# A change to a kernel

A Trainium2 kernel in Tile for eight cores. Each change is traced through the code before it is run; then its result is given, and at the end why.

## The inputs

From the reference program:

~~~python
kernel_name = 'mk_flamingo_gated_d1_seqx_r8_948102'
~~~

The reference program's inputs, by name, type and shape, before any split over the cores:

~~~text
x: bfloat16 [16, 256, 128]
ctx_1024: bfloat16 [16, 1601, 128]
g_xattn: bfloat16 [1]
g_ffn: bfloat16 [1]
L0_xattn_Wq: bfloat16 [16, 128, 8]
L0_xattn_Wk: bfloat16 [16, 128, 8]
L0_xattn_Wv: bfloat16 [16, 128, 8]
L0_xattn_Wo: bfloat16 [128, 128]
L0_ffn_router_w: bfloat16 [8, 128]
L0_ffn_w1: bfloat16 [8, 512, 128]
L0_ffn_b1: bfloat16 [8, 512]
L0_ffn_w2: bfloat16 [8, 128, 512]
L0_ffn_b2: bfloat16 [8, 128]
~~~

## The kernel

This version passes the check below.

~~~python
import concourse.bass as bass
import concourse.tile as tile
from concourse import mybir
from concourse.masks import make_identity
F32 = mybir.dt.float32
BF = mybir.dt.bfloat16
I32 = mybir.dt.int32
U32 = mybir.dt.uint32
A = mybir.AluOpType
AF = mybir.ActivationFunctionType
AX = mybir.AxisListType
M = 1601
MT = 12
LIMIT = 64.0
def input_shard_spec():
    c = ("core_a", "core_b", "hbm")
    return {"x": (c, None, None), "ctx_1024": (c, None, None)}
def kernel(tc, ins, outs):
    nc = tc.nc
    x, ctx, out = ins["x"], ins["ctx_1024"], outs[0]
    from contextlib import ExitStack
    with ExitStack() as es:
        P = es.enter_context(tc.sbuf_pool(name="const", bufs=1))
        W = es.enter_context(tc.sbuf_pool(name="work", bufs=2))
        PP = es.enter_context(tc.sbuf_pool(name="probs", bufs=5))
        PS = es.enter_context(tc.psum_pool(name="ps", bufs=2))
        PO = es.enter_context(tc.psum_pool(name="po", bufs=1))
        def S_tile(dt=F32):
            return PS.tile([128, 3, 512 if dt == F32 else 1024], dt, name="S", tag="S")
        def m_tile(dt=F32):
            return PO.tile([128, 512 if dt == F32 else 1024], dt, name="m", tag="m")
        xs = P.tile([128, 4, 128], BF, name="xs")
        wn = P.tile([48, 128, 8], BF, name="wn")
        cs = [P.tile([128, MT, 128], BF, name=f"cs{b}") for b in range(2)]
        ctl = [P.tile([65, 128], BF, name=f"ctl{b}") for b in range(2)]
        def ctx_view(b):
            return ctx[b, 0:1536, :].rearrange("(p t) d -> p t d", t=MT)
        xv = x.rearrange("b (p i) d -> p b i d", p=128)
        xsv = xs[:].rearrange("p (b i) d -> p b i d", b=2)
        nc.sync.dma_start(out=xsv, in_=xv)
        nc.scalar.dma_start(out=wn[0:16], in_=ins["L0_xattn_Wq"][:, :, :])
        nc.sync.dma_start(out=cs[0][:, 0:4, :], in_=ctx_view(0)[:, 0:4, :])
        nc.scalar.dma_start(out=wn[16:32], in_=ins["L0_xattn_Wk"][:, :, :])
        nc.scalar.dma_start(out=wn[32:48], in_=ins["L0_xattn_Wv"][:, :, :])
        nc.sync.dma_start(out=cs[0][:, 4:12, :], in_=ctx_view(0)[:, 4:12, :])
        nc.sync.dma_start(out=ctl[0][:], in_=ctx[0, 1536:1601, :])
        nc.sync.dma_start(out=cs[1][:], in_=ctx_view(1))
        nc.sync.dma_start(out=ctl[1][:], in_=ctx[1, 1536:1601, :])
        won = P.tile([128, 128], BF, name="won")
        nc.sync.dma_start(out=won[:], in_=ins["L0_xattn_Wo"][:, :])
        rwn = P.tile([8, 128], BF, name="rwn")
        nc.sync.dma_start(out=rwn[:], in_=ins["L0_ffn_router_w"][:, :])
        b1n = P.tile([32, 128], BF, name="b1n")
        nc.sync.dma_start(out=b1n[:], in_=ins["L0_ffn_b1"].rearrange("e (t p) -> (e t) p", p=128))
        b2n = P.tile([8, 128], BF, name="b2n")
        nc.sync.dma_start(out=b2n[:], in_=ins["L0_ffn_b2"][:, :])
        gg = P.tile([128, 2], BF, name="gg")
        nc.sync.dma_start(out=gg[:, 0:1], in_=ins["g_xattn"][None, :].to_broadcast((128, 1)))
        nc.sync.dma_start(out=gg[:, 1:2], in_=ins["g_ffn"][None, :].to_broadcast((128, 1)))
        w1n = P.tile([128, 32, 128], BF, name="w1n")
        nc.sync.dma_start(out=w1n[:], in_=ins["L0_ffn_w1"].rearrange("e (t p) c -> p (e t) c", p=128))
        w2n = P.tile([128, 8, 512], BF, name="w2n")
        nc.sync.dma_start(out=w2n[:], in_=ins["L0_ffn_w2"].rearrange("e c h -> c e h"))
        ident = P.tile([128, 128], BF, name="ident")
        make_identity(nc, ident[:])
        epsc = P.tile([128, 4], F32, name="epsc")
        nc.gpsimd.memset(epsc[:], -0.5)
        ec = P.tile([128, 8], F32, name="ec")
        nc.gpsimd.memset(ec[:], 2.718281828459045)
        m16 = P.tile([128, 16], BF, name="m16")
        nc.gpsimd.memset(m16[:], 1.0)
        nc.gpsimd.affine_select(m16[:], m16[:], compare_op=A.is_ge, fill=0.0, base=0, pattern=[[-8, 16]], channel_multiplier=1)
        nc.gpsimd.affine_select(m16[:], m16[:], compare_op=A.is_ge, fill=0.0, base=7, pattern=[[8, 16]], channel_multiplier=-1)
        m4 = P.tile([128, 4], BF, name="m4")
        with nc.allow_low_precision(reason="0/1 sums"):
            nc.vector.tensor_reduce(m4[:], m16[:].rearrange("p (r h) -> p h r", r=4), AX.X, A.add)
        im = P.tile([64, 16], BF, name="im")
        nc.gpsimd.tensor_copy(im[0:32, :], ident[0:32, 0:16])
        nc.gpsimd.tensor_copy(im[32:64, :], ident[32:64, 32:48])
        on16 = P.tile([16, 128], BF, name="on16")
        nc.gpsimd.memset(on16[:], 1.0)
        it8 = P.tile([128, 8], F32, name="it8")
        nc.gpsimd.iota(it8[:], pattern=[[1, 8]], base=0, channel_multiplier=0, allow_small_or_imprecise_dtypes=True)
        tg = P.tile([128, 2], F32, name="tg")
        VF = [P.tile([128, MT, 16, 9], BF, name=f"VF{b}") for b in range(2)]
        VA = [P.tile([128, 16, 9], BF, name=f"VA{b}") for b in range(2)]
        VB = [P.tile([128, 16, 9], BF, name=f"VB{b}") for b in range(2)]
        Vl = P.tile([64, 16, 9], BF, name="Vl")
        for b in range(2):
            nc.gpsimd.memset(VF[b][:, :, :, 8], 1.0)
            nc.gpsimd.memset(VA[b][:], 0.0)
            nc.gpsimd.memset(VB[b][:], 0.0)
            nc.gpsimd.memset(VA[b][0:64, :, 8], 1.0)
            nc.gpsimd.memset(VB[b][64:128, :, 8], 1.0)
        nc.gpsimd.tensor_copy(Vl[:, :, 8], im[:])
        kl = [P.tile([128, 32], BF, name=f"kl{b}") for b in range(2)]
        for b in range(2):
            nc.gpsimd.memset(kl[b][:], 0.0)
        wt = P.tile([128, 3, 16, 8], BF, name="wt")
        wps = m_tile(BF)
        for e in range(8):
            nc.tensor.transpose(wps[:, e * 48 : (e + 1) * 48], wn[:, :, e], ident[0:48, 0:48])
        for i in range(3):
            nc.vector.tensor_copy(
                wt[:, i], wps[:, 0:384].rearrange("p (e w h) -> p w h e", e=8, w=3)[:, i]
            )
        wq, wk, wv = (wt[:, i].rearrange("p h e -> p (h e)") for i in range(3))
        def layernorm(src, dst, n):
            st = W.tile([128, n, 6], F32, name="st", tag="st")
            mv = W.tile([128, n, 2], F32, name="mv", tag="mv")
            rs = W.tile([128, n], F32, name="rs", tag="rs")
            for i in range(n):
                nc.vector.bn_stats(st[:, i], src[:, i])
            for i in range(n):
                nc.vector.bn_aggr(mv[:, i], st[:, i])
            nc.gpsimd.tensor_scalar(rs[:], mv[:, :, 1], 1e-5, 0.0, A.add, A.add)
            nc.gpsimd.tensor_tensor(rs[:], rs[:], epsc[:, 0:n], A.pow)
            for i in range(n):
                nc.vector.tensor_scalar(dst[:, i], src[:, i], mv[:, i, 0:1], rs[:, i : i + 1], A.subtract, A.mult)
        xn = P.tile([128, 4, 128], BF, name="xn")
        xnT = P.tile([128, 512], BF, name="xnT")
        qT = P.tile([128, 512], BF, name="qT")
        qb = [P.tile([128, 4, 128], BF, name=f"qb{u}") for u in range(4)]
        def q_proj(b, mk):
            layernorm(xs[:, 2 * b : 2 * b + 2], xn[:, 2 * b : 2 * b + 2], 2)
            yield
            t = mk(BF)
            for i in range(2):
                nc.tensor.transpose(t[:, i * 128 : (i + 1) * 128], xn[:, 2 * b + i], ident[:])
            s = slice(256 * b, 256 * b + 256)
            nc.vector.tensor_copy(xnT[:, s], t[:, 0:256])
            yield
            t = mk(F32)
            nc.tensor.matmul(t[:, 0:256], lhsT=wq, rhs=xnT[:, s], start=True, stop=True)
            nc.vector.tensor_copy(qT[:, s], t[:, 0:256])
            yield
            for i in range(2):
                u = 2 * b + i
                nc.vector.tensor_tensor(
                    qb[u][:],
                    qT[:, u * 128 : (u + 1) * 128].unsqueeze(1).to_broadcast((128, 4, 128)),
                    m4[:].unsqueeze(2).to_broadcast((128, 4, 128)),
                    A.mult,
                )
                yield
        ctxT = [P.tile([128, M], BF, name=f"ctxT{b}") for b in range(2)]
        kT = [P.tile([128, M], BF, name=f"kT{b}") for b in range(2)]
        def kv_chunk(b, t0, n, mk, cp):
            t = mk(BF)
            s = slice(128 * t0, 128 * (t0 + n))
            for i in range(n):
                nc.tensor.transpose(t[:, i * 128 : (i + 1) * 128], cs[b][:, t0 + i], ident[:])
            cp(ctxT[b][:, s], t[:, 0 : 128 * n])
            yield
            t = mk(F32)
            nc.tensor.matmul(t[:, 0 : 128 * n], lhsT=wk, rhs=ctxT[b][:, s], start=True, stop=True)
            cp(kT[b][:, s], t[:, 0 : 128 * n])
            yield
            t = mk(F32)
            for i in range(n):
                nc.tensor.matmul(
                    t[:, i * 128 : (i + 1) * 128], lhsT=ctxT[b][:, 128 * (t0 + i) : 128 * (t0 + i + 1)], rhs=wv,
                    start=True, stop=True,
                )
            for i in range(0, n, 2):
                nc.vector.tensor_copy(
                    VF[b][:, t0 + i : t0 + i + 2, :, 0:8],
                    t[:, i * 128 : i * 128 + 256].rearrange("p (t h e) -> p t h e", t=2, h=16),
                )
            yield
        def kv_tail(b, mk):
            t = mk(BF)
            nc.tensor.transpose(t[:, 0:65], ctl[b][:], ident[0:65, 0:65])
            nc.vector.tensor_copy(ctxT[b][:, 1536:1601], t[:, 0:65])
            yield
            t = mk(F32)
            nc.tensor.matmul(t[:, 0:65], lhsT=wk, rhs=ctxT[b][:, 1536:1601], start=True, stop=True)
            nc.vector.tensor_copy(kT[b][:, 1536:1601], t[:, 0:65])
            nc.vector.tensor_tensor(
                kl[b][:, 0:16], m16[:], kT[b][:, 1600:1601].to_broadcast((128, 16)), A.mult
            )
            yield
            t = mk(F32)
            for o in (0, 64):
                nc.tensor.matmul(
                    t[o : o + 64, 0:128], lhsT=ctxT[b][:, 1536:1600], rhs=wv, start=True, stop=True
                )
            nc.vector.tensor_copy(VA[b][0:64, :, 0:8], t[0:64, 0:128].rearrange("p (h e) -> p h e", h=16))
            nc.vector.tensor_copy(VB[b][64:128, :, 0:8], t[64:128, 0:128].rearrange("p (h e) -> p h e", h=16))
            yield
            cr = W.tile([128, 32], BF, name="cr", tag="cr")
            nc.vector.tensor_copy(cr[:], ctxT[b][:, 1600:1601].to_broadcast((128, 32)))
            t = mk(F32)
            r = slice(32 * b, 32 * b + 32)
            nc.tensor.matmul(t[r, 0:128], lhsT=cr[:], rhs=wv, start=True, stop=True)
            nc.vector.tensor_tensor(
                Vl[r, :, 0:8],
                t[r, 0:128].rearrange("p (h e) -> p h e", h=16),
                im[r, :].unsqueeze(2).to_broadcast((32, 16, 8)),
                A.mult,
            )
            yield
        woT = P.tile([128, 128], BF, name="woT")
        rwT = P.tile([128, 8], BF, name="rwT")
        w1T = P.tile([128, 32, 128], BF, name="w1T")
        w2T = P.tile([128, 32, 128], BF, name="w2T")
        bd = P.tile([128, 32], F32, name="bd")
        def small_weights():
            nc.scalar.activation(tg[:], gg[:], AF.Tanh)
            t = m_tile(BF)
            nc.tensor.transpose(t[:, 0:128], won[:], ident[:])
            nc.tensor.transpose(t[:, 128:136], rwn[:], ident[0:8, 0:8])
            nc.tensor.transpose(t[:, 136:168], b1n[:], ident[0:32, 0:32])
            nc.vector.tensor_copy(woT[:], t[:, 0:128])
            nc.vector.tensor_copy(rwT[:], t[:, 128:136])
            nc.vector.tensor_copy(bd[:], t[:, 136:168])
            yield
        def ffn_weights():
            sw = P.tile([128, 32], F32, name="sw")
            for j in range(8):
                s = slice(4 * j, 4 * j + 4)
                nc.vector.tensor_reduce(sw[:, s], w1n[:, s], AX.X, A.add)
                nc.gpsimd.tensor_tensor(sw[:, s], bd[:, s], sw[:, s], A.subtract)
                nc.gpsimd.tensor_scalar(sw[:, s], sw[:, s], 1.0 / 128, 0.0, A.mult, A.add)
                nc.gpsimd.tensor_tensor(
                    w1n[:, s], w1n[:, s], sw[:, s].unsqueeze(2).to_broadcast((128, 4, 128)), A.add
                )
                t = m_tile(BF)
                for i in range(4):
                    nc.tensor.transpose(t[:, i * 128 : (i + 1) * 128], w2n[:, j, i * 128 : (i + 1) * 128], ident[:])
                nc.vector.tensor_copy(w2T[:, s], t[:, 0:512])
                yield
            for j in range(8):
                s = slice(4 * j, 4 * j + 4)
                t = m_tile(BF)
                for i in range(4):
                    nc.tensor.transpose(t[:, i * 128 : (i + 1) * 128], w1n[:, 4 * j + i], ident[:])
                nc.vector.tensor_copy(w1T[:, s], t[:, 0:512])
                yield
        flag = P.tile([1, 1], I32, name="flag")
        def bound():
            mx = P.tile([16, 10], F32, name="bmx")
            sq = P.tile([128, 512], BF, name="bsq")
            def one(src, n, col):
                nc.gpsimd.tensor_tensor(sq[:, 0:n], src, src, A.mult)
                t = m_tile(F32)
                nc.tensor.matmul(t[0:16, 0:n], lhsT=m16[:], rhs=sq[:, 0:n], start=True, stop=True)
                nc.vector.tensor_reduce(mx[:, col : col + 1], t[0:16, 0:n], AX.X, A.max)
            one(qT[:], 512, 0)
            yield
            for b in range(2):
                for c in range(4):
                    n = 512 if c < 3 else 65
                    one(kT[b][:, 512 * c : 512 * c + n], n, 1 + 4 * b + c)
                    yield
            km = P.tile([16, 2], F32, name="bkm")
            nc.vector.tensor_reduce(km[:, 0:1], mx[:, 1:9], AX.X, A.max)
            nc.vector.tensor_tensor(km[:, 1:2], km[:, 0:1], mx[:, 0:1], A.mult)
            ok = P.tile([16, 2], BF, name="bok")
            nc.vector.memset(ok[:, 1:2], 1.0)
            nc.vector.tensor_scalar(ok[:, 0:1], km[:, 1:2], (8.0 * LIMIT) ** 2, None, A.is_le)
            yield
            t = m_tile(F32)
            nc.tensor.matmul(t[0:1, 0:1], lhsT=ok[:, 0:1], rhs=ok[:, 1:2], start=True, stop=True)
            nc.vector.tensor_scalar(flag[:], t[0:1, 0:1], 16.0, None, A.is_lt)
            yield
        Osb = [P.tile([128, 16, 9], F32, name=f"Osb{u}") for u in range(4)]
        def bank_list():
            L = []
            for b in range(2):
                ua, ub = 2 * b, 2 * b + 1
                full = lambda u: [("f", u, kt, rg) for kt in range(MT) for rg in range(4)]
                tail = [("t", b, None, rg) for rg in range(4)]
                L += full(ua) + tail + full(ub)
            return L
        def attention(nm=None, bg=None):
            st = {}
            L = bank_list()
            groups = [L[i : i + 3] for i in range(0, len(L), 3)]
            left = {u: 12 * 4 + 5 for u in range(4)}
            p1 = P.tile([64, 256], BF, name="p1", tag="p1")
            tails = {}
            Sg = {}
            def scores(g):
                S = S_tile()
                Sg[g] = S
                for j, (k, u, kt, rg) in enumerate(groups[g]):
                    r = slice(32 * rg, 32 * rg + 32)
                    if k == "f":
                        parts = [(u, 0, 128, kT[u // 2][r, kt * 128 : (kt + 1) * 128])]
                    else:
                        parts = [(2 * u + i, 64 * i, 64, kT[u][r, 1536:1600]) for i in range(2)]
                    for uu, o, n, lhs in parts:
                        nc.tensor.matmul(
                            S[o : o + n, j, :], lhsT=lhs, rhs=qb[uu][r].rearrange("p h q -> p (h q)"),
                            start=True, stop=nm is None, skip_group_check=nm is not None,
                        )
                        if nm is not None:
                            nc.tensor.matmul(
                                S[o : o + n, j, :], lhsT=on16[:, 0:n],
                                rhs=nm[uu][0][:, 4 * rg : 4 * rg + 4].rearrange("p h q -> p (h q)"),
                                start=False, stop=True, skip_group_check=True,
                            )
            def leftover():
                t = m_tile(F32)
                for b in range(2):
                    r = slice(32 * b, 32 * b + 32)
                    nc.tensor.matmul(
                        t[r, 0:256], lhsT=kl[b][:], rhs=qT[:, 256 * b : 256 * b + 256],
                        start=True, stop=nm is None, skip_group_check=nm is not None,
                    )
                    if nm is not None:
                        for i in range(2):
                            nc.tensor.matmul(
                                t[r, 128 * i : 128 * i + 128], lhsT=ident[0:16, 0:32], rhs=nm[2 * b + i][1][:],
                                start=False, stop=True, skip_group_check=True,
                            )
                nc.scalar.activation(p1[:], t[0:64, 0:256], AF.Exp, scale=0.125)
            def pv(u, lhs, rhs, c0, c1):
                if u not in st:
                    st[u] = PO.tile([128, 144], F32, name="O", tag="O")
                    start = True
                else:
                    start = False
                nc.tensor.matmul(st[u][:, c0:c1], lhsT=lhs, rhs=rhs, start=start, stop=True, skip_group_check=True)
            def done(u, n=1):
                left[u] -= n
                if left[u] == 0:
                    nc.vector.tensor_copy(Osb[u][:].rearrange("p h e -> p (h e)"), st[u][:])
                    return True
                return False
            def pv_tail(u):
                b = u // 2
                VV = (VA, VB)[u % 2][b]
                for rg in range(4):
                    Pt, j = tails[(b, rg)]
                    for h in range(4):
                        hh = 4 * rg + h
                        pv(u, Pt[:, j, h * 128 : (h + 1) * 128], VV[:, hh, :], hh * 9, hh * 9 + 9)
                    done(u)
                r = slice(32 * b, 32 * b + 32)
                q0 = 128 * (u % 2)
                pv(u, p1[r, q0 : q0 + 128], Vl[r].rearrange("p h e -> p (h e)"), 0, 144)
                return done(u)
            scores(0)
            scores(1)
            for g in range(len(groups)):
                nb = len(groups[g])
                keep = any(k[0] == "t" for k in groups[g])
                if keep:
                    Pt = P.tile([128, 3, 512], BF, name=f"Pt{g}", tag=f"Pt{g}")
                else:
                    Pt = PP.tile([128, 3, 512], BF, name="Pt", tag="Pt")
                nc.scalar.activation(
                    Pt[:, 0:nb].rearrange("p a b -> p (a b)"), Sg[g][:, 0:nb].rearrange("p a b -> p (a b)"), AF.Exp, scale=0.125
                )
                del Sg[g]
                if g + 2 < len(groups):
                    scores(g + 2)
                if g == 12:
                    leftover()
                for j, (k, u, kt, rg) in enumerate(groups[g]):
                    if k == "t":
                        tails[(u, rg)] = (Pt, j)
                        if rg == 3:
                            if pv_tail(2 * u):
                                yield 2 * u
                        continue
                    if u % 2 == 1 and kt == 0 and rg == 0:
                        pv_tail(u)
                    for h in range(4):
                        hh = 4 * rg + h
                        pv(u, Pt[:, j, h * 128 : (h + 1) * 128], VF[u // 2][:, kt, hh, :], hh * 9, hh * 9 + 9)
                    if done(u):
                        yield u
                yield None
        x1 = P.tile([128, 4, 128], F32, name="x1")
        xn2 = P.tile([128, 4, 128], BF, name="xn2")
        xn2T = P.tile([128, 4, 128], BF, name="xn2T")
        xp1 = P.tile([128, 512], BF, name="xp1")
        cw = P.tile([128, 4, 8], F32, name="cw")
        def post(u):
            rl = W.tile([128, 16], F32, name="rl", tag="rl")
            o = W.tile([128, 16, 8], BF, name="o", tag="o")
            oT = W.tile([128, 128], BF, name="oT", tag="oT")
            nc.vector.reciprocal(rl[:], Osb[u][:, :, 8])
            nc.vector.tensor_tensor(o[:], Osb[u][:, :, 0:8], rl[:].unsqueeze(2).to_broadcast((128, 16, 8)), A.mult)
            yield
            t = m_tile(BF)
            nc.tensor.transpose(t[:, 0:128], o[:].rearrange("p h e -> p (h e)"), ident[:])
            nc.vector.tensor_copy(oT[:], t[:, 0:128])
            yield
            t = m_tile(F32)
            nc.tensor.matmul(t[:, 0:128], lhsT=oT[:], rhs=woT[:], start=True, stop=True)
            nc.vector.scalar_tensor_tensor(x1[:, u], t[:, 0:128], tg[:, 0:1], xs[:, u], A.mult, A.add)
            yield
            layernorm(x1[:, u : u + 1], xn2[:, u : u + 1], 1)
            yield
            t = m_tile(BF)
            nc.tensor.transpose(t[:, 0:128], xn2[:, u], ident[:])
            nc.vector.tensor_copy(xn2T[:, u], t[:, 0:128])
            nc.vector.tensor_scalar(xp1[:, 128 * u : 128 * u + 128], t[:, 0:128], 1.0, None, A.add)
            yield
            t = m_tile(F32)
            nc.tensor.matmul(t[:, 0:8], lhsT=xn2T[:, u], rhs=rwT[:], start=True, stop=True)
            lg = W.tile([128, 8], F32, name="lg", tag="lg")
            nc.vector.tensor_copy(lg[:], t[:, 0:8])
            yield
            v8 = W.tile([128, 8], F32, name="v8", tag="v8")
            i8 = W.tile([128, 8], U32, name="i8", tag="i8")
            if8 = W.tile([128, 2], F32, name="if8", tag="if8")
            nc.vector.max(v8[:], lg[:])
            nc.vector.max_index(i8[:], v8[:], lg[:])
            nc.vector.tensor_copy(if8[:], i8[:, 0:2])
            d8 = W.tile([128, 8], F32, name="d8", tag="d8")
            nc.vector.tensor_scalar(d8[:], v8[:], v8[:, 0:1], None, A.subtract)
            nc.gpsimd.tensor_tensor(d8[:], ec[:], d8[:], A.pow)
            yield
            z = W.tile([128, 4], F32, name="z", tag="z")
            nc.vector.tensor_reduce(z[:, 0:1], d8[:], AX.X, A.add)
            nc.vector.tensor_tensor(z[:, 1:2], d8[:, 0:1], d8[:, 1:2], A.add)
            nc.vector.scalar_tensor_tensor(z[:, 2:3], z[:, 0:1], 1e-8, z[:, 1:2], A.mult, A.add)
            nc.vector.reciprocal(z[:, 3:4], z[:, 2:3])
            c2 = W.tile([128, 2], F32, name="c2", tag="c2")
            nc.vector.tensor_scalar(c2[:], d8[:, 0:2], z[:, 3:4], tg[:, 1:2], A.mult, A.mult)
            yield
            oh = W.tile([128, 8], F32, name="oh", tag="oh")
            nc.vector.tensor_scalar(oh[:], it8[:], if8[:, 0:1], c2[:, 0:1], A.is_equal, A.mult)
            nc.vector.tensor_scalar(cw[:, u], it8[:], if8[:, 1:2], c2[:, 1:2], A.is_equal, A.mult)
            nc.vector.tensor_tensor(cw[:, u], cw[:, u], oh[:], A.add)
            cb = W.tile([128, 8], BF, name="cb", tag="cb")
            nc.vector.tensor_copy(cb[:], cw[:, u])
            yield
            t = m_tile(BF)
            nc.tensor.transpose(t[0:8, 0:128], cb[:], ident[:])
            cT = W.tile([8, 128], BF, name="cT", tag="cT")
            nc.vector.tensor_copy(cT[:], t[0:8, 0:128])
            yield
            t = m_tile(F32)
            nc.tensor.matmul(t[:, 0:128], lhsT=cT[:], rhs=b2n[:], start=True, stop=True)
            nc.vector.tensor_tensor(x1[:, u], x1[:, u], t[:, 0:128], A.add)
            yield
        ob = P.tile([128, 4, 128], BF, name="ob")
        acc = P.tile([128, 4, 128], F32, name="acc")
        def ffn(u0, n):
            N = 128 * n
            per = 3 // n
            xr = slice(128 * u0, 128 * (u0 + n))
            for e0 in range(0, 8, per):
                ex = list(range(e0, min(8, e0 + per)))
                S = S_tile()
                Sf = S[:].rearrange("p a b -> p (a b)")
                hT = W.tile([128, 1536], BF, name="hT", tag="hT")
                for j, e in enumerate(ex):
                    for t in range(4):
                        c = (4 * j + t) * N
                        while c < (4 * j + t + 1) * N:
                            c1 = min((4 * j + t + 1) * N, (c // 512 + 1) * 512)
                            o = c - (4 * j + t) * N
                            nc.tensor.matmul(
                                Sf[:, c:c1], lhsT=w1T[:, 4 * e + t], rhs=xp1[:, 128 * u0 + o : 128 * u0 + o + c1 - c],
                                start=True, stop=True, skip_group_check=True,
                            )
                            c = c1
                w = len(ex) * 4 * N
                nc.scalar.activation(hT[:, 0:w], Sf[:, 0:w], AF.Gelu_apprx_tanh)
                for j, e in enumerate(ex):
                    t = PO.tile([128, n, 128], F32, name="y", tag="m" if e % 2 else "O")
                    for i in range(n):
                        for k in range(4):
                            c = (4 * j + k) * N + 128 * i
                            nc.tensor.matmul(
                                t[:, i], lhsT=hT[:, c : c + 128], rhs=w2T[:, 4 * e + k], start=k == 0, stop=k == 3
                            )
                    for i in range(n):
                        u = u0 + i
                        src = x1[:, u] if e == 0 else acc[:, u]
                        dst = ob[:, u] if e == 7 else acc[:, u]
                        nc.vector.scalar_tensor_tensor(dst, t[:, i], cw[:, u, e : e + 1], src, A.mult, A.add)
        def row_max():
            nms = []
            for u in range(4):
                b = u // 2
                mx = P.tile([128, 16], F32, name="smx", tag="smx")
                part = P.tile([128, 4], F32, name="spt", tag="spt")
                for h in range(16):
                    rg, hq = h // 4, h % 4
                    r = slice(32 * rg, 32 * rg + 32)
                    for c in range(4):
                        n = 512 if c < 3 else 65
                        t = m_tile(F32)
                        nc.tensor.matmul(t[:, 0:n], lhsT=qb[u][r, hq], rhs=kT[b][r, 512 * c : 512 * c + n], start=True, stop=True)
                        nc.vector.tensor_reduce(part[:, c : c + 1], t[:, 0:n], AX.X, A.max)
                    nc.vector.tensor_reduce(mx[:, h : h + 1], part[:], AX.X, A.max)
                nb = P.tile([128, 16], BF, name="snb", tag="snb")
                nc.vector.tensor_scalar(nb[:], mx[:], -1.0, None, A.mult)
                t = m_tile(BF)
                nc.tensor.transpose(t[0:16, 0:128], nb[:], ident[:])
                nT = P.tile([16, 128], BF, name=f"snT{u}")
                nc.vector.tensor_copy(nT[:], t[0:16, 0:128])
                blk = P.tile([16, 16, 128], BF, name=f"sbk{u}")
                nc.vector.tensor_tensor(
                    blk[:], nT[:].unsqueeze(1).to_broadcast((16, 16, 128)),
                    ident[0:16, 0:16].unsqueeze(2).to_broadcast((16, 16, 128)), A.mult,
                )
                nms.append((blk, nT))
            return nms
        def run(gen):
            for _ in gen:
                pass
        def Sbank(dt):
            t = S_tile(dt)
            return t[:, 0]
        vcp = lambda o, i: nc.vector.tensor_copy(o, i)
        run(kv_chunk(0, 0, 4, Sbank, lambda o, i: nc.scalar.copy(o, i)))
        run(q_proj(0, m_tile))
        def halves(b, t0):
            return [kv_chunk(b, t, 2, m_tile, vcp) for t in range(t0, MT, 2)]
        early = halves(0, 4) + [kv_tail(0, m_tile), q_proj(1, m_tile)] + halves(1, 0) + [kv_tail(1, m_tile)]
        jobs = early + [small_weights(), bound(), ffn_weights()]
        def step():
            while jobs:
                if next(jobs[0], "end") != "end":
                    return
                jobs.pop(0)
        with tc.manual_schedule(engines={mybir.EngineType.PE, mybir.EngineType.Activation}):
            credit = 0.0
            for ev in attention():
                if ev is not None:
                    if ev < 3:
                        jobs.append(post(ev))
                    continue
                credit += 2.0 if jobs and jobs[0] in early else 1.5
                while credit >= 1:
                    step()
                    credit -= 1
            while jobs:
                step()
        v = nc.values_load(
            flag[0:1, 0:1], min_val=0, max_val=1,
            skip_runtime_bounds_check_because="the flag is 0 or 1 by construction",
        )
        with tc.If(v != 0):
            run(attention(row_max()))
            for u in range(3):
                run(post(u))
        every = P.tile([128, 8, 4, 128], BF, name="every")
        ov = out.rearrange("(r b) (p i) d -> p r b i d", r=8, p=128)
        evb = every[:].rearrange("p r (b i) d -> p r b i d", b=2)
        run(post(3))
        ffn(0, 3)
        ffn(3, 1)
        ring = dict(replica_groups=[list(range(8))], sems=1)
        for lo, hi in ((0, 3), (3, 4)):
            dst = every[:, :, lo:hi]
            with tc.collective(shared_outs=[dst], **ring) as cc:
                (recv,) = cc.sems
                cc.remote_dma_broadcast_einops(
                    dst, ob[:, lo:hi], remote_sem=recv, repeat="R p u f -> S p R u f"
                )
                cc.wait_inc(recv, 16, acquire=[dst])
            if lo == 0:
                nc.sync.dma_start(out=ov[:, :, 0], in_=evb[:, :, 0])
                nc.scalar.dma_start(out=ov[:, :, 1, 0], in_=evb[:, :, 1, 0])
            else:
                nc.sync.dma_start(out=ov[:, 0:4, 1, 1], in_=evb[:, 0:4, 1, 1])
                nc.scalar.dma_start(out=ov[:, 4:8, 1, 1], in_=evb[:, 4:8, 1, 1])
~~~

## The check

Each version is built for the chip and then run in the instruction-level simulator with its race detector on. The run must end, and the outputs must be finite and agree with the reference within bounds. A version can fail by a data race, a semaphore race, a deadlock, NaN or inf, wrong values, a read of memory that it has not written, or a refusal by the build. The simulator fills memory that was never written with NaN and refuses most reads of bytes that still belong to an earlier tile. Tile gives a tile its slot at its first write; tiles of one tag take their slots in the order in which the code first writes them, while other ready work may be reordered; a deadlock over slots is found when the kernel is built.

## Change 1, to the kernel above

~~~diff
--- before.py
+++ after.py
@@ -11,7 +11,7 @@
 AX = mybir.AxisListType
 M = 1601
 MT = 12
-LIMIT = 64.0
+LIMIT = 72.0
 def input_shard_spec():
     c = ("core_a", "core_b", "hbm")
     return {"x": (c, None, None), "ctx_1024": (c, None, None)}
@@ -37,12 +37,12 @@
             return ctx[b, 0:1536, :].rearrange("(p t) d -> p t d", t=MT)
         xv = x.rearrange("b (p i) d -> p b i d", p=128)
         xsv = xs[:].rearrange("p (b i) d -> p b i d", b=2)
-        nc.sync.dma_start(out=xsv, in_=xv)
-        nc.scalar.dma_start(out=wn[0:16], in_=ins["L0_xattn_Wq"][:, :, :])
-        nc.sync.dma_start(out=cs[0][:, 0:4, :], in_=ctx_view(0)[:, 0:4, :])
-        nc.scalar.dma_start(out=wn[16:32], in_=ins["L0_xattn_Wk"][:, :, :])
-        nc.scalar.dma_start(out=wn[32:48], in_=ins["L0_xattn_Wv"][:, :, :])
-        nc.sync.dma_start(out=cs[0][:, 4:12, :], in_=ctx_view(0)[:, 4:12, :])
+        nc.scalar.dma_start(out=xsv, in_=xv)
+        for i, n in enumerate(("Wk", "Wq", "Wv")):
+            nc.sync.dma_start(out=wn[16 * i : 16 * i + 16], in_=ins["L0_xattn_" + n][:, :, :])
+        nc.scalar.dma_start(out=cs[0][:, 0:4, :], in_=ctx_view(0)[:, 0:4, :])
+        nc.sync.dma_start(out=cs[0][:, 4:8, :], in_=ctx_view(0)[:, 4:8, :])
+        nc.sync.dma_start(out=cs[0][:, 8:12, :], in_=ctx_view(0)[:, 8:12, :])
         nc.sync.dma_start(out=ctl[0][:], in_=ctx[0, 1536:1601, :])
         nc.sync.dma_start(out=cs[1][:], in_=ctx_view(1))
         nc.sync.dma_start(out=ctl[1][:], in_=ctx[1, 1536:1601, :])
@@ -74,6 +74,8 @@
         m4 = P.tile([128, 4], BF, name="m4")
         with nc.allow_low_precision(reason="0/1 sums"):
             nc.vector.tensor_reduce(m4[:], m16[:].rearrange("p (r h) -> p h r", r=4), AX.X, A.add)
+        m4f = P.tile([128, 4], F32, name="m4f")
+        nc.vector.tensor_copy(m4f[:], m4[:])
         im = P.tile([64, 16], BF, name="im")
         nc.gpsimd.tensor_copy(im[0:32, :], ident[0:32, 0:16])
         nc.gpsimd.tensor_copy(im[32:64, :], ident[32:64, 32:48])
@@ -87,7 +89,6 @@
         VB = [P.tile([128, 16, 9], BF, name=f"VB{b}") for b in range(2)]
         Vl = P.tile([64, 16, 9], BF, name="Vl")
         for b in range(2):
-            nc.gpsimd.memset(VF[b][:, :, :, 8], 1.0)
             nc.gpsimd.memset(VA[b][:], 0.0)
             nc.gpsimd.memset(VB[b][:], 0.0)
             nc.gpsimd.memset(VA[b][0:64, :, 8], 1.0)
@@ -96,15 +97,18 @@
         kl = [P.tile([128, 32], BF, name=f"kl{b}") for b in range(2)]
         for b in range(2):
             nc.gpsimd.memset(kl[b][:], 0.0)
+        def late_constants():
+            for b in range(2):
+                nc.vector.memset(VF[b][:, :, :, 8], 1.0)
         wt = P.tile([128, 3, 16, 8], BF, name="wt")
-        wps = m_tile(BF)
+        wps = PO.tile([128, 1024], BF, name="wps", tag="O")
         for e in range(8):
             nc.tensor.transpose(wps[:, e * 48 : (e + 1) * 48], wn[:, :, e], ident[0:48, 0:48])
         for i in range(3):
             nc.vector.tensor_copy(
                 wt[:, i], wps[:, 0:384].rearrange("p (e w h) -> p w h e", e=8, w=3)[:, i]
             )
-        wq, wk, wv = (wt[:, i].rearrange("p h e -> p (h e)") for i in range(3))
+        wk, wq, wv = (wt[:, i].rearrange("p h e -> p (h e)") for i in range(3))
         def layernorm(src, dst, n):
             st = W.tile([128, n, 6], F32, name="st", tag="st")
             mv = W.tile([128, n, 2], F32, name="mv", tag="mv")
@@ -121,28 +125,30 @@
         xnT = P.tile([128, 512], BF, name="xnT")
         qT = P.tile([128, 512], BF, name="qT")
         qb = [P.tile([128, 4, 128], BF, name=f"qb{u}") for u in range(4)]
-        def q_proj(b, mk):
-            layernorm(xs[:, 2 * b : 2 * b + 2], xn[:, 2 * b : 2 * b + 2], 2)
-            yield
+        def q_proj(u, n, mk, both=False):
+            layernorm(xs[:, u : u + n], xn[:, u : u + n], n)
+            yield 3
             t = mk(BF)
-            for i in range(2):
-                nc.tensor.transpose(t[:, i * 128 : (i + 1) * 128], xn[:, 2 * b + i], ident[:])
-            s = slice(256 * b, 256 * b + 256)
-            nc.vector.tensor_copy(xnT[:, s], t[:, 0:256])
-            yield
+            for i in range(n):
+                nc.tensor.transpose(t[:, i * 128 : (i + 1) * 128], xn[:, u + i], ident[:])
+            s = slice(128 * u, 128 * (u + n))
+            nc.vector.tensor_copy(xnT[:, s], t[:, 0 : 128 * n])
+            yield 1
             t = mk(F32)
-            nc.tensor.matmul(t[:, 0:256], lhsT=wq, rhs=xnT[:, s], start=True, stop=True)
-            nc.vector.tensor_copy(qT[:, s], t[:, 0:256])
-            yield
-            for i in range(2):
-                u = 2 * b + i
+            nc.tensor.matmul(t[:, 0 : 128 * n], lhsT=wq, rhs=xnT[:, s], start=True, stop=True)
+            for i in range(n):
+                src = t[:, i * 128 : (i + 1) * 128]
+                k = 2 if both else 4
                 nc.vector.tensor_tensor(
-                    qb[u][:],
-                    qT[:, u * 128 : (u + 1) * 128].unsqueeze(1).to_broadcast((128, 4, 128)),
-                    m4[:].unsqueeze(2).to_broadcast((128, 4, 128)),
+                    qb[u + i][:, 0:k],
+                    src.unsqueeze(1).to_broadcast((128, k, 128)),
+                    m4[:, 0:k].unsqueeze(2).to_broadcast((128, k, 128)),
                     A.mult,
                 )
-                yield
+                for j in range(k, 4):
+                    nc.scalar.mul(qb[u + i][:, j], src, m4f[:, j : j + 1])
+            nc.vector.tensor_copy(qT[:, s], t[:, 0 : 128 * n])
+            yield 1
         ctxT = [P.tile([128, M], BF, name=f"ctxT{b}") for b in range(2)]
         kT = [P.tile([128, M], BF, name=f"kT{b}") for b in range(2)]
         def kv_chunk(b, t0, n, mk, cp):
@@ -162,11 +168,10 @@
                     t[:, i * 128 : (i + 1) * 128], lhsT=ctxT[b][:, 128 * (t0 + i) : 128 * (t0 + i + 1)], rhs=wv,
                     start=True, stop=True,
                 )
-            for i in range(0, n, 2):
-                nc.vector.tensor_copy(
-                    VF[b][:, t0 + i : t0 + i + 2, :, 0:8],
-                    t[:, i * 128 : i * 128 + 256].rearrange("p (t h e) -> p t h e", t=2, h=16),
-                )
+            nc.vector.tensor_copy(
+                VF[b][:, t0 : t0 + n, :, 0:8].rearrange("p t h e -> p (t h) e"),
+                t[:, 0 : n * 128].rearrange("p (g e) -> p g e", e=8),
+            )
             yield
         def kv_tail(b, mk):
             t = mk(BF)
@@ -250,8 +255,8 @@
             yield
             for b in range(2):
                 for c in range(4):
-                    n = 512 if c < 3 else 65
-                    one(kT[b][:, 512 * c : 512 * c + n], n, 1 + 4 * b + c)
+                    n = 400 if c < 3 else 401
+                    one(kT[b][:, 400 * c : 400 * c + n], n, 1 + 4 * b + c)
                     yield
             km = P.tile([16, 2], F32, name="bkm")
             nc.vector.tensor_reduce(km[:, 0:1], mx[:, 1:9], AX.X, A.max)
@@ -301,10 +306,10 @@
                                 rhs=nm[uu][0][:, 4 * rg : 4 * rg + 4].rearrange("p h q -> p (h q)"),
                                 start=False, stop=True, skip_group_check=True,
                             )
-            def leftover():
+            def leftover(b):
                 t = m_tile(F32)
-                for b in range(2):
-                    r = slice(32 * b, 32 * b + 32)
+                r = slice(32 * b, 32 * b + 32)
+                if True:
                     nc.tensor.matmul(
                         t[r, 0:256], lhsT=kl[b][:], rhs=qT[:, 256 * b : 256 * b + 256],
                         start=True, stop=nm is None, skip_group_check=nm is not None,
@@ -315,7 +320,7 @@
                                 t[r, 128 * i : 128 * i + 128], lhsT=ident[0:16, 0:32], rhs=nm[2 * b + i][1][:],
                                 start=False, stop=True, skip_group_check=True,
                             )
-                nc.scalar.activation(p1[:], t[0:64, 0:256], AF.Exp, scale=0.125)
+                nc.scalar.activation(p1[r], t[r, 0:256], AF.Exp, scale=0.125)
             def pv(u, lhs, rhs, c0, c1):
                 if u not in st:
                     st[u] = PO.tile([128, 144], F32, name="O", tag="O")
@@ -357,8 +362,8 @@
                 del Sg[g]
                 if g + 2 < len(groups):
                     scores(g + 2)
-                if g == 12:
-                    leftover()
+                if g in (14, 46):
+                    leftover(g // 32)
                 for j, (k, u, kt, rg) in enumerate(groups[g]):
                     if k == "t":
                         tails[(u, rg)] = (Pt, j)
@@ -385,27 +390,25 @@
             oT = W.tile([128, 128], BF, name="oT", tag="oT")
             nc.vector.reciprocal(rl[:], Osb[u][:, :, 8])
             nc.vector.tensor_tensor(o[:], Osb[u][:, :, 0:8], rl[:].unsqueeze(2).to_broadcast((128, 16, 8)), A.mult)
-            yield
+            yield 1
             t = m_tile(BF)
             nc.tensor.transpose(t[:, 0:128], o[:].rearrange("p h e -> p (h e)"), ident[:])
             nc.vector.tensor_copy(oT[:], t[:, 0:128])
-            yield
+            yield 1
             t = m_tile(F32)
             nc.tensor.matmul(t[:, 0:128], lhsT=oT[:], rhs=woT[:], start=True, stop=True)
             nc.vector.scalar_tensor_tensor(x1[:, u], t[:, 0:128], tg[:, 0:1], xs[:, u], A.mult, A.add)
-            yield
             layernorm(x1[:, u : u + 1], xn2[:, u : u + 1], 1)
-            yield
+            yield 3
             t = m_tile(BF)
             nc.tensor.transpose(t[:, 0:128], xn2[:, u], ident[:])
             nc.vector.tensor_copy(xn2T[:, u], t[:, 0:128])
             nc.vector.tensor_scalar(xp1[:, 128 * u : 128 * u + 128], t[:, 0:128], 1.0, None, A.add)
-            yield
+            yield 1
             t = m_tile(F32)
             nc.tensor.matmul(t[:, 0:8], lhsT=xn2T[:, u], rhs=rwT[:], start=True, stop=True)
             lg = W.tile([128, 8], F32, name="lg", tag="lg")
             nc.vector.tensor_copy(lg[:], t[:, 0:8])
-            yield
             v8 = W.tile([128, 8], F32, name="v8", tag="v8")
             i8 = W.tile([128, 8], U32, name="i8", tag="i8")
             if8 = W.tile([128, 2], F32, name="if8", tag="if8")
@@ -415,7 +418,6 @@
             d8 = W.tile([128, 8], F32, name="d8", tag="d8")
             nc.vector.tensor_scalar(d8[:], v8[:], v8[:, 0:1], None, A.subtract)
             nc.gpsimd.tensor_tensor(d8[:], ec[:], d8[:], A.pow)
-            yield
             z = W.tile([128, 4], F32, name="z", tag="z")
             nc.vector.tensor_reduce(z[:, 0:1], d8[:], AX.X, A.add)
             nc.vector.tensor_tensor(z[:, 1:2], d8[:, 0:1], d8[:, 1:2], A.add)
@@ -423,23 +425,22 @@
             nc.vector.reciprocal(z[:, 3:4], z[:, 2:3])
             c2 = W.tile([128, 2], F32, name="c2", tag="c2")
             nc.vector.tensor_scalar(c2[:], d8[:, 0:2], z[:, 3:4], tg[:, 1:2], A.mult, A.mult)
-            yield
             oh = W.tile([128, 8], F32, name="oh", tag="oh")
             nc.vector.tensor_scalar(oh[:], it8[:], if8[:, 0:1], c2[:, 0:1], A.is_equal, A.mult)
             nc.vector.tensor_scalar(cw[:, u], it8[:], if8[:, 1:2], c2[:, 1:2], A.is_equal, A.mult)
             nc.vector.tensor_tensor(cw[:, u], cw[:, u], oh[:], A.add)
             cb = W.tile([128, 8], BF, name="cb", tag="cb")
             nc.vector.tensor_copy(cb[:], cw[:, u])
-            yield
+            yield 5
             t = m_tile(BF)
             nc.tensor.transpose(t[0:8, 0:128], cb[:], ident[:])
             cT = W.tile([8, 128], BF, name="cT", tag="cT")
             nc.vector.tensor_copy(cT[:], t[0:8, 0:128])
-            yield
+            yield 1
             t = m_tile(F32)
             nc.tensor.matmul(t[:, 0:128], lhsT=cT[:], rhs=b2n[:], start=True, stop=True)
             nc.vector.tensor_tensor(x1[:, u], x1[:, u], t[:, 0:128], A.add)
-            yield
+            yield 1
         ob = P.tile([128, 4, 128], BF, name="ob")
         acc = P.tile([128, 4, 128], F32, name="acc")
         def ffn(u0, n):
@@ -512,30 +513,46 @@
             t = S_tile(dt)
             return t[:, 0]
         vcp = lambda o, i: nc.vector.tensor_copy(o, i)
-        run(kv_chunk(0, 0, 4, Sbank, lambda o, i: nc.scalar.copy(o, i)))
-        run(q_proj(0, m_tile))
-        def halves(b, t0):
-            return [kv_chunk(b, t, 2, m_tile, vcp) for t in range(t0, MT, 2)]
-        early = halves(0, 4) + [kv_tail(0, m_tile), q_proj(1, m_tile)] + halves(1, 0) + [kv_tail(1, m_tile)]
-        jobs = early + [small_weights(), bound(), ffn_weights()]
-        def step():
-            while jobs:
-                if next(jobs[0], "end") != "end":
+        acp = lambda o, i: nc.scalar.copy(o, i)
+        c0, c1 = kv_chunk(0, 0, 4, Sbank, acp), kv_chunk(0, 4, 4, Sbank, acp)
+        next(c0)
+        next(c0)
+        run(q_proj(0, 1, m_tile, both=True))
+        next(c1)
+        next(c1)
+        late_constants()
+        next(c0)
+        early = [c1, kv_chunk(0, 8, 4, m_tile, vcp), small_weights(), q_proj(1, 1, m_tile), kv_tail(0, m_tile), q_proj(2, 2, m_tile)]
+        early += [kv_chunk(1, t, 3, m_tile, vcp) for t in range(0, MT, 3)] + [kv_tail(1, m_tile)]
+        low = early + [bound(), ffn_weights()]
+        high = []
+        def step(g):
+            for job in high:
+                if job[1] <= g:
+                    k = next(job[0], "end")
+                    if k == "end":
+                        high.remove(job)
+                        continue
+                    job[1] = g + (k or 1)
                     return
-                jobs.pop(0)
+            while low:
+                if next(low[0], "end") != "end":
+                    return
+                low.pop(0)
         with tc.manual_schedule(engines={mybir.EngineType.PE, mybir.EngineType.Activation}):
-            credit = 0.0
+            g = 0
             for ev in attention():
                 if ev is not None:
                     if ev < 3:
-                        jobs.append(post(ev))
+                        p = post(ev)
+                        high.append([p, g + next(p)])
                     continue
-                credit += 2.0 if jobs and jobs[0] in early else 1.5
-                while credit >= 1:
-                    step()
-                    credit -= 1
-            while jobs:
-                step()
+                step(g)
+                g += 1
+            print("left", len(low), len(high))
+            while low or high:
+                step(g)
+                g += 1
         v = nc.values_load(
             flag[0:1, 0:1], min_val=0, max_val=1,
             skip_runtime_bounds_check_because="the flag is 0 or 1 by construction",
~~~

### Trace

1. Hunks in order.
 - `LIMIT` 64 → 72.
 - Input DMAs change queue, and `wn` rows become Wk, Wq, Wv.
 - `m4f` is added, a [128,4] F32 copy of `m4`.
 - The VF ones move to `late_constants` on VectorE.
 - `wps` moves to PSUM tag "O", and the names become `wk, wq, wv`.
 - `q_proj(u, n, mk, both)` masks from PSUM and can use `nc.scalar.mul`.
 - The V copy becomes one copy with merged dims.
 - `bound` uses chunks 400/401.
 - `leftover(b)` is split, at g = 14 and 46.
 - `post` has fewer yields, now numbered.
 - The driver has `low`/`high` lists and one step per group. `c1` uses S tiles and is half run before attention.

2. Weights. Rows 0:16 are Wk, 16:32 Wq, 32:48 Wv. The transposes put w at columns e*48 + w*16 + h, `wt[:, i]` takes w=i, and the unpacking reads `wk, wq, wv`. Order agrees.

3. PSUM space. S is 2 × 3 banks, "m" one, "O" one: 8. `wps` is 128 x 1024 bf16 = 2 KiB, one bank. Its readers, three vector copies, precede the first `st[0]` write in the code, so the one O slot passes from `wps` to `st[0]`.

4. V copy. `VF[b][:, t0:t0+n, :, 0:8]` has t step 144 and h step 9; 16 × 9 = 144, so (t h) merges with step 9. For n=4, 64 groups of 8 match 512 columns; for n=3, 48 groups match 384. Column 8 is not touched by it. The ones are written by `late_constants()` before the third segment of `c0` and before any `pv`, so column 8 is defined.

5. `q_proj(0, 1, m_tile, both=True)`: `qb[0][:, 0:2]` is written by VectorE from one PSUM input with `m4` in SBUF; `qb[0][:, 2]` and `[:, 3]` by ScalarE with a [128,1] fp32 scale, a pointer operand form the Trainium skill describes for ACTIVATE. Both engines read the same m bank. Is that a collision? The skill's PSUM page says two engines on one bank × quadrant raise an error, reads included; Tile's tracker serializes same-bank pairs within a tensor, and `t` is one tensor. The mask is 0/1, so rounding once from fp32 equals the former value.

6. Does one step per group supply data in time? L has 200 entries, 67 groups. Iteration g emits `scores(g + 2)` before `step(g)`, so scores of group G see steps up to G-3. Before the loop kT[0] tiles 0-7 and V 0-3 exist, and `qb[0]`.
 Low segments: step 0 V 4-7; 1-3 chunk (0,8,4); 4 `small_weights`; 5-7 `q_proj(1,1)`; 8-11 `kv_tail(0)`; 12-14 `q_proj(2,2)`; 15-17 chunk (1,0).
 Tile 8 is entry 32, group 10, emitted at iteration 8; kT came at step 2. V tile 4 is entry 16, group 5; V came at step 0. Tail entry 48 is group 16, emitted at 14; its kT came at step 9, `qb[1]` at 7. All earlier.

7. `leftover(0)` at g=14 reads `kl[0]` (step 9) and `qT[:, 0:256]` (u=0 before the loop, u=1 at step 7). `pv_tail(0)` at entry 51, group 17, reads VA/VB[0] (step 10), Vl rows 0:32 (step 11), and p1[0:32] (iteration 14). Only rows 0:32 of p1 are read until 46, so the unwritten half is not met.

8. Event 0 comes in iteration 17; `post(0)` runs its first segment there and is due at 18. Its further segments take steps 18, 19, 22, 23, 28, 29, and it ends at 30, where `continue` lets a low segment run. Low: 20, 21, 24 chunk (1,3); 25-27 (1,6); 30-32 (1,9); 33 `kv_tail(1)` first.
 Event 1 at entry 99, group 33, puts high work at 34, 35, 38, 39, 44, 45; the tail continues at 36 (kT, kl), 37 (VA/VB), 40 (Vl).
 Needs: entry 100 is group 33, emitted at 31, with kT[1] tile 0 at step 16 and `qb[2]` at 14. Tile 9 is entry 136, group 45, emitted at 43, kT at 31; its V at step 32 precedes iteration 45. Tail entry 148 is group 49, emitted at 47, kT at 36. `leftover(1)` at 46 has `kl[1]` from 36. `pv_tail(2)` at entry 151, group 50, has Vl from 40. All written first.

9. `bound` starts at step 41, after `qT` (14) and `kT` (36). Chunks 0:400, 400:800, 800:1200, 1200:1601 cover 1601, and `mx` columns 1 to 8 are filled. `post` uses `tg`, `woT`, `rwT` from step 4. `post(2)`, event 2 at iteration 50, ends by 63. Remaining `ffn_weights` segments run in the `while` loop, which raises g so a due time is always reached. `high.remove` inside the `for` can skip an entry for one step, with no loss.

10. S slots, the doubtful place. `c1`'s third segment runs at step 0 with `Sbank`. Slots: scores(0) in A, scores(1) in B, exp(0) frees A, scores(2) in A. Then `c1`'s tile needs B, freed by exp(1), which the code writes later, in iteration 1. PE and Activation are held in order by `manual_schedule`. Cycle? PE: scores(2), pv(0), V of c1 (waits for exp(1)), scores(3). Activation: exp(0), exp(1), exp(2). exp(1) needs scores(1), already ahead on PE, and one of five Pt slots. It does not need `c1`. After it, c1's matmuls run, VectorE copies to VF and frees B, scores(3) follows. There is no cycle if each engine keeps its own order. Were the order joint across both engines, exp(1) would stand behind c1 and stick; the definition of `manual_schedule` is not printed, and its argument is a set of engines.

11. m slot: each m tile is read out by copies traced in the same segment before the next m write; `leftover` frees it through its exp in the same iteration. No wait on later work.

12. `LIMIT` 72: exp(72) is about 2e31, and 1601 of these about 3e34, inside fp32 and bf16 range; exp(-72) about 5e-32 is still normal. The reciprocal stays finite.

13. The recheck of the fallback: `leftover(b)` with `nm` writes `t[r]` for r = 32b only, and exp reads the same rows; `row_max` keeps its own 512/65 chunks. The broadcast and output section is unchanged.

14. Weighing. No read precedes its write, bank use is 8, and the numbers agree. The riskiest new access is c1's S tile at step 0, closed by the exp on `Sg[1]`, which depends only on earlier scores. A build deadlock there is the main remaining doubt, and after it acceptance of `m4f[:, j : j + 1]` by `nc.scalar.mul`. The forecast is a pass.

Verdict before the run: it passes the check (chance of passing: 79 in 100).

### Result

The version passed the check.

## Why change 1 passed

A near version read memory that it had not written, or went out of bounds:

~~~text
concourse.bass_interp.WorkerFailure: Worker process crashed during simulation: 1 (exit code 1), 2 (exit code 1), 3 (exit code 1), 4 (exit code 1), 5 (exit code 1), 6 (exit code 1), 7 (exit code 1), 8 (exit code 1)
Worker 1 raised RuntimeError: Attempt to read data for sbuf tensor qT_200 (id: 41) accessed memory that's uninitialized
(The other workers' errors are in this exception's `raised`, and on stderr.)
~~~

From that version to this one:

~~~diff
--- before.py
+++ after.py
@@ -307,8 +307,8 @@
                                 start=False, stop=True, skip_group_check=True,
                             )
-            def leftover():
+            def leftover(b):
                 t = m_tile(F32)
-                for b in range(2):
-                    r = slice(32 * b, 32 * b + 32)
+                r = slice(32 * b, 32 * b + 32)
+                if True:
                     nc.tensor.matmul(
                         t[r, 0:256], lhsT=kl[b][:], rhs=qT[:, 256 * b : 256 * b + 256],
@@ -321,5 +321,5 @@
                                 start=False, stop=True, skip_group_check=True,
                             )
-                nc.scalar.activation(p1[:], t[0:64, 0:256], AF.Exp, scale=0.125)
+                nc.scalar.activation(p1[r], t[r, 0:256], AF.Exp, scale=0.125)
             def pv(u, lhs, rhs, c0, c1):
                 if u not in st:
@@ -363,6 +363,6 @@
                 if g + 2 < len(groups):
                     scores(g + 2)
-                if g == 12:
-                    leftover()
+                if g in (14, 46):
+                    leftover(g // 32)
                 for j, (k, u, kt, rg) in enumerate(groups[g]):
                     if k == "t":
@@ -523,7 +523,7 @@
         late_constants()
         next(c0)
-        early = [c1, kv_chunk(0, 8, 4, m_tile, vcp), q_proj(1, 1, m_tile), kv_tail(0, m_tile), q_proj(2, 2, m_tile)]
+        early = [c1, kv_chunk(0, 8, 4, m_tile, vcp), small_weights(), q_proj(1, 1, m_tile), kv_tail(0, m_tile), q_proj(2, 2, m_tile)]
         early += [kv_chunk(1, t, 3, m_tile, vcp) for t in range(0, MT, 3)] + [kv_tail(1, m_tile)]
-        low = early + [small_weights(), bound(), ffn_weights()]
+        low = early + [bound(), ffn_weights()]
         high = []
         def step(g):
~~~

The riskiest place is `leftover`, which reads `qT` at fixed group indexes while background steps write it. A read traced before the first write of the bytes that it reads gets unwritten bytes; this rule rests on the code and the message.

In the near version, `if g == 12: leftover()` ran both halves before that iteration's step. One step per group then gave `c1` step 0, `kv_chunk(0, 8, 4, ...)` 1-3, `q_proj(1, 1, m_tile)` 4-6, `kv_tail(0, m_tile)` 7-10 and `q_proj(2, 2, m_tile)` 11-13. The copy `nc.vector.tensor_copy(qT[:, s], ...)` for columns 256:512 came at step 13, after the read. The message names `qT_200`, and the only other reader of `qT`, `bound`, is traced after step 13, so this is the pair.

Here `leftover(0)` at 14 reads columns 0:256, complete at step 7, and `leftover(1)` at 46 reads columns written at step 14 and `kl[1]` written at step 36. The split is decisive for `qT`: with `small_weights()` moved forward, a joint call at 14 would still precede step 14. The move itself removes a second fault, which the message does not show: in the near version `post(0)` reads `woT` at step 19, while `small_weights()` still stood behind `kv_tail(1)`.

The original kernel's joint call found `qT` ready because two early steps ran per group. Its `kl[1]` was still zero there, since `kv_tail(1)` came later; outside the fallback that one key then scored zero, and the version still passed. This version computes it.

The trace in hindsight. Step 7 decided it: it gave `leftover(0)` only `qT[:, 0:256]`, ready at step 7, and step 8 placed `leftover(1)` after `kl[1]` at 36. Recounted: 200 entries, 67 groups, and post work at 18, 19, 22, 23, 28 and 29 all agree. Step 7 did not say what the old joint call would have done, so the danger was closed without being named. Step 10 rested on the unprinted meaning of `manual_schedule`; the result settles that the build finds no slot deadlock there. It also settles that the build accepts `m4f[:, j : j + 1]` in `nc.scalar.mul`. The pass shows nothing about the chip.

To carry over. When a change slows or reorders background jobs under a fixed engine order, recount the step at which each buffer is written against every reader placed at a fixed loop index, and check each half of a joint read separately.
